# Two-layer heterogeneous graph attention with typed linears and layer normalization

A Trainium2 kernel in Tile, and a series of changes to it. Each change is traced through the code, then its result is given.

Nodes are ranked by type class and degree into blocks of 128, and each superblock holds up to `SB` = 4 blocks. On the fast path, for every block, Pool indirect DMAs gather key and value rows from `tabs[l]` into the 50-slot ring `kvr`. Vector instructions form the scores in `a`, while Vector and Scalar instructions in the generator `finished` form the softmax weights and the weighted sums. The generator `nodes` then runs the typed linear and normalization on the PE, Scalar and Vector engines. In the last layer it writes tiles `o`, whose rows `put_out` scatters to `out`; generators interleave this work in program order, and Tile derives the waits from the tile accesses and slot releases.

## The inputs

The reference program's inputs, by name, type and shape:

~~~text
x: float32 [6250, 128]
src: int32 [100000]
dst: int32 [100000]
edge_type_32: int32 [100000]
node_type_16: int32 [6250]
L0_gnn_Wk: float32 [2, 16, 128, 128]
L0_gnn_Wq: float32 [2, 16, 128, 128]
L0_gnn_Wv: float32 [2, 16, 128, 128]
L0_gnn_Wa: float32 [2, 16, 128, 128]
L0_gnn_Watt: float32 [2, 8, 32, 16, 16]
L0_gnn_Wmsg: float32 [2, 8, 32, 16, 16]
L0_gnn_pri: float32 [2, 8, 32]
L0_gnn_skip: float32 [2, 16]
L0_gnn_ln_g: float32 [2, 128]
L0_gnn_ln_b: float32 [2, 128]
L0_gnn_ff_w: float32 [128, 128]
L0_gnn_ff_b: float32 [128]
~~~

## The kernel

This version passes the check below. Parts that the changes do not touch are left out, as marked.

~~~python
from contextlib import ExitStack
import concourse.bass as bass
import concourse.tile as tile
from concourse import mybir
from concourse.bass import ds
from concourse.masks import make_identity
from concourse._compat import with_exitstack
F32 = mybir.dt.float32
BF16 = mybir.dt.bfloat16
I32 = mybir.dt.int32
AF = mybir.ActivationFunctionType
ALU = mybir.AluOpType
AX = mybir.AxisListType
PSUM = bass.MemoryType.PSUM
DRAM = bass.MemoryType.DRAM
P = 128
J = 17
BIG = 1.0e30
LN_EPS = 1e-5
SB = 4
NC = 4
BINS = P // NC
CH = 4
MOST = 8
SLOTS = 50
def bins_of_degrees(lam):
    return max(0, int(lam - 3.0 * lam ** 0.5))
def blocks_and_slots(n, lam):
    import math
    tail, p, below = [], math.exp(-lam), 0.0
    for d in range(int(20 * lam) + 60):
        tail.append(max(1.0 - below, 0.0))
        below += p
        p *= lam / (d + 1)
    low = bins_of_degrees(lam)
    def most(mean):
        return mean + 4.0 * math.sqrt(mean) + 1.0
    many = next(d for d in range(low + 1, len(tail)) if most(n * tail[d]) <= P)
    assert many - low < BINS
    deepest = max(d for d in range(len(tail)) if n * tail[d] >= 5e-4)
    of_class = [n / NC * ((1.0 if d <= low else tail[d]) - tail[many]) for d in range(many)]
    own = int((of_class[0] - 4.0 * math.sqrt(of_class[0])) // P)
    def beyond(mean, dev, room):
        u = (mean - room) / dev
        at, up = math.exp(-u * u / 2) / math.sqrt(2 * math.pi), (1 + math.erf(u / 2 ** 0.5)) / 2
        m = dev * (u * up + at)
        return m, math.sqrt(max(dev * dev * ((u * u + 1) * up + u * at) - m * m, 0.0))
    left = []
    for mean in of_class:
        m, dev = beyond(mean, math.sqrt(mean), own * P)
        some = 1.0 if m > 1e-3 else 0.0
        one = NC * m + 4.0 * math.sqrt(NC) * dev + some
        m, dev = beyond(own * P, math.sqrt(mean), mean)
        share = mean * NC / n
        two = (mean * NC + 4.0 * math.sqrt(n * share * max(1 - share, 0.0) + 1.0) - NC * own * P
               + NC * m + 4.0 * math.sqrt(NC) * dev + 1.0)
        left.append(min(one, two) if some else one)
    rest = -(-int(n - NC * own * P - n * tail[many] + 4.0 * math.sqrt(n * tail[many]) + 1.0) // P)
    def slots(counts, b):
        return max([1] + [d for d in range(1, many) if counts[d] > b * P + 0.5])
    return (many, own, [slots([most(m) for m in of_class], b) for b in range(own)], [deepest],
            [slots(left, b) for b in range(rest)])
# ... lines 63 to 94 left out
):
    nc = tc.nc
    N, D = out.shape
    NP = x.shape[0]
    NT = NP // P
    EC = src.shape[1]
    NCH = EC // J
    L, TY, _, _ = Wk.shape
    _, H, RT, HS, _ = Watt.shape
    HP = H // 2
    TG = RT // 16
    TC = TY // NC
    LOW = bins_of_degrees(P * EC / N)
    MANY, CB, own_slots, top_slots, rest_slots = blocks_and_slots(N, P * EC / N)
    KB = own_slots * NC + top_slots + rest_slots
    NB = len(KB)
    TOP0 = NC * CB * P
    REST0 = TOP0 + P
    RB = len(rest_slots)
    NR = NB * P
    KO = [sum(KB[:b]) for b in range(NB)]
    KS = sum(KB)
    PAD = P * EC + P
    STB0 = 4
    NEAR = 64
    AHEAD = 14
    assert D == P and H * HS == D and H == 8 and HS == 16 and EC % J == 0 and NP > N and L == 2
    assert max(KB) * H + P <= 512 and max(KB) <= P and min(KB) >= CH and NR >= NP and NB <= P and TY == NC * TC
    WIN = SB * P
    LO, HI = windows_of_types(N, NP - N, TY, WIN)
    WC = max(HI[t] - LO[t] for t in range(TY)) + WIN
    WB = -(-WC // P)
    keep = ctx.enter_context(tc.tile_pool(name="keep", bufs=1))
    wts = ctx.enter_context(tc.tile_pool(name="wts", bufs=1))
    dram = ctx.enter_context(tc.tile_pool(name="dram", bufs=1, space=DRAM))
    tabs = [dram.tile([NP * RT, 2 * D], F32, name=f"tab{l}") for l in range(L)]
    kvs = dram.tile([PAD, 1], I32, name="kvs")
    typed = dram.tile([NB, P], BF16, name="typed")
    xrd = dram.tile([NR, D], F32, name="xrd")
    hrd = dram.tile([NR, D], F32, name="hrd")
    qrd = [dram.tile([NR, D], F32, name=f"qrd{l}") for l in range(L)]
    ident = keep.tile([P, P], F32, name="ident")
    make_identity(nc, ident)
    ell = keep.tile([P, KS], I32, name="ell")
    neg = keep.tile([P, KS], F32, name="neg")
    degr = keep.tile([P, NB], F32, name="degr")
    nonempty = keep.tile([P, NB], F32, name="nonempty")
    start = keep.tile([P, NB], I32, name="start")
    node = keep.tile([P, NB], I32, name="node")
    row2 = keep.tile([P, TG, NB], I32, name="row2")
    alpha = keep.tile([P, L, NB], F32, name="alpha")
    beta = keep.tile([P, L, NB], F32, name="beta")
    over = keep.tile([1, 1], I32, name="over")
    deepest = keep.tile([1, 1], I32, name="deepest")
    wkqv = wts.tile([P, 3, TY, D], F32, name="wkqv")
    wq0 = wts.tile([P, TY, D], F32, name="wq0")
    wa = wts.tile([P, TY, D], F32, name="wa")
    bdk = wts.tile([P, RT, 2 * HS], F32, name="bdk")
    bdv = wts.tile([P, RT, 2 * HS], F32, name="bdv")
    prit = wts.tile([P, RT], F32, name="prit")
    gt = wts.tile([P, L, D], F32, name="gt")
    bt = wts.tile([P, L, D], F32, name="bt")
    ffw = wts.tile([P, D], F32, name="ffw")
    ffb = wts.tile([1, D], F32, name="ffb")
    one_row = wts.tile([1, P], F32, name="one_row")
    def load_typed(to, w):
        nc.scalar.dma_start(to, w.rearrange("t d o -> d t o"))
# ... lines 162 to 172 left out
    def scale_edge_weights():
        nc.vector.tensor_scalar(prit, prit, 1.0 / float(HS) ** 0.5, None, op0=ALU.mult)
        nc.vector.tensor_tensor(bdk, bdk, prit.unsqueeze(2).to_broadcast([P, RT, 2 * HS]),
                                op=ALU.mult)
    def load_first():
        load_typed(wkqv[:, 0], Wk[0])
        load_typed(wkqv[:, 1], Wv[0])
        load_edge_weights(0)
        scale_edge_weights()
# ... lines 182 to 190 left out
    def superblocks(n):
        k = -(-n // SB)
        for c in range(k):
            yield n * c // k, n * (c + 1) // k - n * c // k
    def rows(ap, i0, k):
        return ap[i0 * P:(i0 + k) * P, :].rearrange("(i p) d -> p i d", p=P)
    def masked(pool, types, ntb, hT, n):
        for t in types:
            xm = pool.tile([P, SB * P], F32, name="xm", bufs=TC)
            nc.vector.scalar_tensor_tensor(xm[:, :n], ntb[:, :n], float(t), hT[:, :n],
                                           op0=ALU.is_equal, op1=ALU.mult)
            yield t, xm
    def typed_linear(pool, types, ntb, hT, n, outs):
        types = list(types)
        for t, xm in masked(pool, types, ntb, hT, n):
            for ps, w in outs:
                nc.tensor.matmul(ps[:, :n], w[:, t, :], xm[:, :n],
                                 start=(t == types[0]), stop=(t == types[-1]))
    def transposed(nps, src_of, k):
        tr = nps.tile([P, SB * P], F32, name="nb")
        for i in range(k):
            nc.tensor.transpose(tr[:, i * P:(i + 1) * P], src_of(i), ident)
        return tr
    def table_block(pool, ps_pool, kT, vT, i, share, bufs, store, w=1):
        for tg in range(TG):
            tt = slice(tg * 16, (tg + 1) * 16)
            st = pool.tile([P, 16, 2 * D], F32, name="st", bufs=bufs)
            for half, (yT, bd) in enumerate(((kT, bdk), (vT, bdv))):
                for hp in range(0, HP, w):
                    pt = ps_pool.tile([P, w, SB * P], F32, name="tb").rearrange(
# ... lines 221 to 234 left out
    pp = prep.enter_context(tc.tile_pool(name="prep", bufs=1))
    pp2 = prep.enter_context(tc.tile_pool(name="prep2", bufs=2))
    pps = prep.enter_context(tc.tile_pool(name="prep_ps", bufs=1, space=PSUM))
    dsti = pp.tile([P, EC], I32, name="dsti")
    srci = pp.tile([P, EC], I32, name="srci")
    eti = pp.tile([P, EC], I32, name="eti")
    kvi = pp.tile([P, EC], I32, name="kvi")
    nxt = pp.tile([P, 1], I32, name="nxt")
    nti = pp.tile([P, NT], I32, name="nti")
    ntr = pp.tile([NT, P], I32, name="ntr")
# ... lines 245 to 250 left out
    coli = pp.tile([P, P], I32, name="coli")
    nc.gpsimd.iota(coli, pattern=[[1, P]], base=0, channel_multiplier=0)
    rowi = pp.tile([P, 1], I32, name="rowi")
    nc.gpsimd.iota(rowi, pattern=[[0, 1]], base=0, channel_multiplier=1)
    nodef = pp.tile([P, NT], F32, name="nodef")
    nc.gpsimd.iota(nodef, pattern=[[P, NT]], base=0, channel_multiplier=1,
                   allow_small_or_imprecise_dtypes=True)
    colf = pp.tile([P, P], F32, name="colf")
    nc.vector.tensor_copy(colf, coli)
    rowf = pp.tile([P, 1], F32, name="rowf")
    nc.vector.tensor_copy(rowf, rowi)
    ones = pp.tile([P, P], F32, name="ones")
    nc.vector.memset(ones, 1.0)
    colb = pp.tile([P, P], BF16, name="colb")
    nc.vector.tensor_copy(colb, colf)
    below = pp.tile([P, P], F32, name="below")
    nc.vector.tensor_scalar(below, colf, rowf, None, op0=ALU.is_lt)
    above = pp.tile([P, P], F32, name="above")
    nc.vector.tensor_scalar(above, colf, rowf, None, op0=ALU.is_gt)
    tp = prep.enter_context(tc.tile_pool(name="tp", bufs=2))
    tlin = prep.enter_context(tc.tile_pool(name="tlin", bufs=1, space=PSUM))
    tnb = prep.enter_context(tc.tile_pool(name="tnb", bufs=5, space=PSUM))
    above_b = pp.tile([P, P], BF16, name="above_b")
    nc.vector.tensor_copy(above_b, above)
    ones_b = pp.tile([P, P], BF16, name="ones_b")
    nc.vector.memset(ones_b, 1.0)
    units = pp.tile([P, 2, P], BF16, name="units")
    nc.scalar.copy(units[:, 0], ident)
    nc.scalar.activation(units[:, 1], ident, AF.Copy, scale=float(P))
    base_t = pp.tile([P, 2, TY], F32, name="base_t")
# ... lines 281 to 285 left out
    ntrf = pp.tile([NT, P], F32, name="ntrf")
    nc.vector.tensor_copy(ntrf, ntr)
    nt_ps = pps.tile([P, NT], F32, name="ps")
    nc.tensor.transpose(nt_ps, ntrf, ident[:NT, :NT])
    ntf = pp.tile([P, NT], F32, name="ntf")
    nc.vector.tensor_copy(ntf, nt_ps)
    nc.vector.tensor_copy(nti, ntf)
    ty1 = tp.tile([P, TY, NT], BF16, name="ty1", tag="st", bufs=STB0)
# ... lines 294 to 296 left out
    sums_t = tp.tile([P, 4, wide], F32, name="sums_t", tag="st", bufs=STB0)
    cnt_t, run_t, at_t, got_t = (sums_t[:, i] for i in range(4))
    for h in range(2):
        c_ps = tnb.tile([P, SB * P], F32, name="tb")
# ... lines 301 to 306 left out
    for h in range(2):
        b_ps = tnb.tile([P, SB * P], F32, name="tb")
# ... lines 309 to 313 left out
    place = pp.tile([P, NT], F32, name="place")
    nc.vector.tensor_reduce(place, got_t.rearrange("p (t i) -> p i t", t=TY), axis=AX.X, op=ALU.add)
    placei = pp.tile([P, NT], I32, name="placei")
    nc.vector.tensor_copy(placei, place)
    placep = pp.tile([P, 2, NT], I32, name="placep")
    nc.vector.tensor_single_scalar(placep[:, 0], placei, P - 1, op=ALU.bitwise_and)
    nc.vector.tensor_single_scalar(placep[:, 1], placei, 7, op=ALU.arith_shift_right)
    placeb = pp.tile([P, 2, NT], BF16, name="placeb")
    nc.vector.tensor_copy(placeb, placep)
    row1 = tp.tile([P, NT, P], BF16, name="row1", tag="st", bufs=STB0)
    col1 = tp.tile([P, NT, 2, NT], BF16, name="col1", tag="st", bufs=STB0)
    inv_ps = pps.tile([P, 2, NT], F32, name="ps")
# ... lines 326 to 337 left out
    inv2 = pp.tile([P, 2, NT], F32, name="inv2")
    nc.vector.tensor_copy(inv2, inv_ps)
    inv = pp.tile([P, NT], I32, name="inv")
    nc.vector.scalar_tensor_tensor(inv, inv2[:, 0], float(P), inv2[:, 1], op0=ALU.mult, op1=ALU.add)
    rows1 = pp.tile([P, TG, NT], I32, name="rows1")
    for tg in range(TG):
        nc.vector.tensor_scalar(rows1[:, tg], inv, float(TG), float(tg), op0=ALU.mult, op1=ALU.add)
    first_t = pp.tile([P, 2, TY], F32, name="first_t")
# ... lines 346 to 349 left out
    shift_t = pp.tile([P, TY], I32, name="shift_t")
    nc.vector.tensor_copy(shift_t, first_t[:, 1])
    odd_t = pp.tile([P, 2, TY], F32, name="odd_t")
# ... lines 353 to 356 left out
    odd = pp.tile([P, 1], F32, name="odd")
    nc.vector.tensor_reduce(odd, odd_t.rearrange("p a t -> p (a t)"), axis=AX.X, op=ALU.max)
    nc.vector.scalar_tensor_tensor(kvi, srci, float(RT), eti, op0=ALU.mult, op1=ALU.add)
    falls = pp.tile([P, EC], F32, name="falls", tag="lo")
    nc.vector.tensor_tensor(falls[:, :EC - 1], dsti[:, :EC - 1], dsti[:, 1:], op=ALU.is_gt)
    nc.vector.tensor_tensor(falls[:, EC - 1:], dsti[:, EC - 1:], nxt, op=ALU.is_gt)
    nfalls = pp.tile([P, 2], F32, name="nfalls")
    nc.vector.tensor_reduce(nfalls[:, 0:1], falls, axis=AX.X, op=ALU.add)
    lowest = pp.tile([P, 1], F32, name="lowest")
# ... lines 366 to 369 left out
    nf_ps = pps.tile([P, 1], F32, name="ps")
    nc.tensor.matmul(nf_ps, ones, nfalls[:, 0:1], start=True, stop=True)
    nfi = pp.tile([1, 1], I32, name="nfi")
    nc.vector.tensor_copy(nfi, nf_ps[0:1, :])
    far = pp.tile([P, 1], F32, name="far")
    nc.vector.tensor_scalar(far, nf_ps, 1.0, None, op0=ALU.min)
    deg_far = pp.tile([P, NT], F32, name="deg_far")
    nc.vector.memset(deg_far, 0.0)
    def ordered(got, deg):
        tot_ps = pps.tile([P, NT], F32, name="ps")
        nc.tensor.matmul(tot_ps, ones, deg, start=True, stop=True)
        tot = pp.tile([P, NT], F32, name="tot")
        yield
        nc.vector.tensor_copy(tot, tot_ps)
        pre_ps = pps.tile([P, NT], F32, name="ps")
        nc.tensor.matmul(pre_ps, above, deg, start=True, stop=True)
        ptr = pp.tile([P, NT], F32, name="ptr")
# ... lines 387 to 392 left out
    def degrees_any(got):
        loi = pp.tile([P, EC], I32, name="loi", tag="lo")
        hii = pp.tile([P, EC], I32, name="hii", tag="srci")
        lob = pp.tile([P, EC], BF16, name="lob", tag="eti")
        hib = pp.tile([P, EC], BF16, name="hib", tag="onehot")
# ... lines 398 to 401 left out
        deg_ps = pps.tile([P, NT], F32, name="ps")
        for c in range(NCH):
            cols = slice(c * J, (c + 1) * J)
            ol = tp.tile([P, J, P], BF16, name="ol", tag="st", bufs=STB0)
            oh = tp.tile([P, J, NT], BF16, name="oh", tag="st", bufs=STB0)
# ... lines 407 to 416 left out
    def degrees(got):
        rel = pp.tile([P, EC], F32, name="rel", tag="lo")
        nc.vector.tensor_scalar(rel, dsti, lowest, None, op0=ALU.subtract)
        nid = pp.tile([P, NEAR], I32, name="nid")
        nc.vector.tensor_scalar(nid, colf[:, :NEAR], lowest, None, op0=ALU.add)
        parts = pp.tile([P, 2, NEAR], I32, name="nidparts")
        nc.vector.tensor_single_scalar(parts[:, 0], nid, P - 1, op=ALU.bitwise_and)
        nc.vector.tensor_single_scalar(parts[:, 1], nid, 7, op=ALU.arith_shift_right)
        at = pp.tile([P, 2, NEAR], F32, name="nidat")
        nc.vector.tensor_copy(at, parts)
        yield
        near = pp.tile([P, NEAR], F32, name="near")
        same = pp.tile([P, EC], BF16, name="same_dst", tag="eti")
        deg_ps = pps.tile([P, 2, NT], F32, name="ps")
        def products(c0, ol, oh):
            for c in range(c0, c0 + SB):
                nc.tensor.matmul(deg_ps, ol[:, c - c0, :], oh[:, c - c0],
                                 start=(c == 0), stop=(c == NEAR - 1))
        ready = None
        for c0 in range(0, NEAR, SB):
# ... lines 437 to 442 left out
            neari = pp2.tile([P, SB], I32, name="neari")
            nc.vector.tensor_copy(neari, near[:, sl])
            nears = pp2.tile([P, 2, SB], I32, name="nears")
            nc.vector.tensor_single_scalar(nears[:, 0], neari, P - 1, op=ALU.bitwise_and)
            nc.vector.tensor_single_scalar(nears[:, 1], neari, 7, op=ALU.arith_shift_right)
            ol = pp2.tile([P, SB, P], BF16, name="oc")
            nc.vector.tensor_tensor(ol, at[:, 0, sl].unsqueeze(2).to_broadcast([P, SB, P]),
                                    colf.unsqueeze(1).to_broadcast([P, SB, P]), op=ALU.is_equal)
            oh = pp2.tile([P, SB, 2, NT], BF16, name="rhb")
# ... lines 452 to 464 left out
        deg = pp.tile([P, NT], F32, name="deg")
# ... lines 466 to 471 left out
    cnt = dram.tile([NP + P, 1], I32, name="cnt")
    order = dram.tile([P * EC, 2], I32, name="order")
    with tc.If(unsorted > 0):
# ... lines 475 to 478 left out
        ptri = pp.tile([P, NT], I32, name="ptri")
        nc.vector.tensor_copy(ptri, ptr)
        nc.sync.dma_start(cnt[:NP, 0].rearrange("(i p) -> p i", p=P), ptri)
        with tc.For_i(0, EC, 1) as j:
            pair = pp.tile([P, 2], I32, name="pair")
            nc.vector.tensor_copy(pair[:, 0:1], dsti[:, ds(j, 1)])
            nc.vector.tensor_copy(pair[:, 1:2], kvi[:, ds(j, 1)])
            df = pp.tile([P, 1], F32, name="df")
            nc.vector.tensor_copy(df, pair[:, 0:1])
            c0 = pp.tile([P, 1], I32, name="c0")
# ... lines 489 to 491 left out
            dr_ps = pps.tile([P, P], F32, name="ps")
            nc.tensor.transpose(dr_ps, df.to_broadcast([P, P]), ident)
            same = pp.tile([P, P], F32, name="same")
            nc.vector.tensor_scalar(same, dr_ps, df, None, op0=ALU.is_equal)
            prior = pp.tile([P, P], F32, name="prior")
            nc.vector.tensor_tensor(prior, same, below, op=ALU.mult)
            n_same = pp.tile([P, 1], F32, name="n_same")
            nc.vector.tensor_reduce(n_same, same, axis=AX.X, op=ALU.add)
            n_prior = pp.tile([P, 1], F32, name="n_prior")
            nc.vector.tensor_reduce(n_prior, prior, axis=AX.X, op=ALU.add)
            c0f = pp.tile([P, 1], F32, name="c0f")
            nc.vector.tensor_copy(c0f, c0)
            pos = pp.tile([P, 1], I32, name="pos")
            nc.vector.tensor_tensor(pos, n_prior, c0f, op=ALU.add)
            c1 = pp.tile([P, 1], I32, name="c1")
            nc.vector.tensor_tensor(c1, n_same, c0f, op=ALU.add)
            last = pp.tile([P, 1], F32, name="last")
            nc.vector.tensor_scalar(last, n_prior, 1.0, n_same, op0=ALU.add, op1=ALU.is_equal)
            spare = pp.tile([P, 1], F32, name="spare")
# ... lines 511 to 513 left out
            to = pp.tile([P, 1], I32, name="to")
# ... lines 515 to 521 left out
        both = tp.tile([P, EC, 2], I32, name="both", tag="st", bufs=STB0)
# ... lines 523 to 526 left out
    zrow = pp.tile([P, 1], I32, name="zrow")
    nc.vector.memset(zrow, 0)
    nc.sync.dma_start(kvs[P * EC:, :], zrow)
    zeros = pp.tile([P, 2 * D], F32, name="zeros")
# ... lines 531 to 534 left out
    with tc.manual_schedule(engines={mybir.EngineType.Pool}):
        def rank_order():
# ... lines 537 to 539 left out
            real = pp.tile([P, NT], F32, name="real")
            nc.vector.tensor_scalar(real, nodef, float(N), None, op0=ALU.is_lt)
            nc.vector.tensor_tensor(deg, deg, real, op=ALU.mult)
            clsi = pp.tile([P, NT], I32, name="clsi")
            nc.vector.tensor_single_scalar(clsi, nti, TC.bit_length() - 1,
                                           op=ALU.arith_shift_right)
            key = pp.tile([P, NT], F32, name="key")
# ... lines 547 to 551 left out
            none = pp.tile([P, NT], F32, name="none")
            nc.vector.tensor_scalar(none, real, -1.0, -float(NR + P), op0=ALU.add, op1=ALU.mult)
            nc.vector.tensor_tensor(key, key, none, op=ALU.add)
            keyb = pp.tile([P, NT], BF16, name="keyb")
            nc.vector.tensor_copy(keyb, key)
            def keys_of(i0, k):
                oc = pp2.tile([P, SB, P], BF16, name="oc")
                nc.vector.tensor_tensor(
                    oc[:, :k], keyb[:, i0:i0 + k].unsqueeze(2).to_broadcast([P, k, P]),
                    colb.unsqueeze(1).to_broadcast([P, k, P]), op=ALU.is_equal)
                return oc
            hist_ps = pps.tile([P, NT], F32, name="ps")
# ... lines 564 to 570 left out
            hist = pp.tile([P, NT], F32, name="hist")
            nc.vector.tensor_copy(hist, hist_ps)
            tot = pp.tile([P, 1], F32, name="ctot")
            nc.vector.tensor_reduce(tot, hist, axis=AX.X, op=ALU.add)
            same = pp.tile([P, P], F32, name="sameclass")
            sh = BINS.bit_length() - 1
            cc = pp.tile([P, 2, P], I32, name="cc")
            nc.vector.tensor_single_scalar(cc[:, 0], coli, sh, op=ALU.arith_shift_right)
            nc.vector.tensor_single_scalar(cc[:, 1], coli, BINS - 1, op=ALU.bitwise_and)
            rci = pp.tile([P, 2], I32, name="rci")
            nc.vector.tensor_single_scalar(rci[:, 0:1], rowi, sh, op=ALU.arith_shift_right)
            nc.vector.tensor_single_scalar(rci[:, 1:2], rowi, BINS - 1, op=ALU.bitwise_and)
            rc2 = pp.tile([P, 2], F32, name="rc2")
# ... lines 584 to 586 left out
            first = pp.tile([P, P], F32, name="firstkeys")
            nc.vector.tensor_tensor(first, same, above, op=ALU.mult)
            by = pp.tile([P, 1], F32, name="by")
            nc.vector.scalar_tensor_tensor(by, rc2[:, 1:2], float(NC), rcf,
                                           op0=ALU.mult, op1=ALU.add)
            prior = pp.tile([P, P], F32, name="priorkeys", tag="sameclass")
# ... lines 593 to 595 left out
            few = pp.tile([P, 1], F32, name="few")
            nc.vector.tensor_scalar(few, rc2[:, 1:2], float(BINS - 1 - (MANY - LOW)), None,
                                    op0=ALU.is_gt)
            fewer = pp.tile([P, 1], F32, name="fewer")
            nc.vector.tensor_tensor(fewer, tot, few, op=ALU.mult)
            apart = pp.tile([P, 2], F32, name="apart")
            nc.vector.tensor_tensor(apart[:, 0:1], tot, fewer, op=ALU.subtract)
            suf_ps = pps.tile([P, 1], F32, name="ps")
            nc.tensor.matmul(suf_ps, first, fewer, start=True, stop=True)
            base = pp.tile([P, NT], F32, name="base")
# ... lines 606 to 608 left out
            suf = pp.tile([P, 1], F32, name="suf")
            nc.vector.tensor_copy(suf, suf_ps)
            rest = pp.tile([P, 1], F32, name="rest")
# ... lines 612 to 614 left out
            pre_ps = pps.tile([P, 2], F32, name="ps")
            nc.tensor.matmul(pre_ps, prior, apart, start=True, stop=True)
            yield
            pre = pp.tile([P, 2], F32, name="pre")
            nc.vector.tensor_copy(pre, pre_ps)
            sum_ps = pps.tile([P, 2], F32, name="ps")
            nc.tensor.matmul(sum_ps, ones, apart, start=True, stop=True)
            own = pp.tile([P, 1], F32, name="own")
            nc.vector.scalar_tensor_tensor(own, rcf, float(CB * P), suf, op0=ALU.mult, op1=ALU.add)
            shift = pp.tile([P, 1], F32, name="shift")
# ... lines 625 to 629 left out
            shift_ps = pps.tile([P, P], F32, name="ps")
# ... lines 631 to 635 left out
            full = pp.tile([P, 1], F32, name="full")
# ... lines 637 to 639 left out
            fits = pp.tile([P, 1], F32, name="fits")
            nc.vector.tensor_scalar(fits, full, 0.0, None, op0=ALU.is_le)
            nc.tensor.matmul(shift_ps, shift.to_broadcast([P, P]), ident, start=True, stop=True)
            shifts = pp.tile([P, P], F32, name="shifts", tag="firstkeys")
# ... lines 644 to 646 left out
            basei = pp.tile([P, NT], I32, name="basei")
            nc.vector.tensor_copy(basei, base)
            bases = pp.tile([P, 2, NT], I32, name="bases")
            nc.vector.tensor_single_scalar(bases[:, 0], basei, P - 1, op=ALU.bitwise_and)
            nc.vector.tensor_single_scalar(bases[:, 1], basei, 7, op=ALU.arith_shift_right)
            basesb = pp.tile([P, 2, NT], BF16, name="basesb")
            nc.vector.tensor_copy(basesb, bases)
            yield
            rank = pp.tile([P, NT], F32, name="rank")
            move = pp.tile([P, NT], F32, name="move")
            room = pp.tile([P, NT], F32, name="past")
            for i0, k in superblocks(NT):
                oc = keys_of(i0, k)
                c_ps = pps.tile([P, SB, P], F32, name="ps")
# ... lines 661 to 666 left out
                to = pp2.tile([P, SB, P], F32, name="rl", bufs=1)
# ... lines 668 to 671 left out
                at = pp2.tile([P, SB, P], F32, name="rm", bufs=1)
# ... lines 673 to 682 left out
            ranki = pp.tile([P, NT], I32, name="ranki")
            nc.vector.tensor_copy(ranki, rank)
            parts = pp.tile([P, 2, NT], I32, name="parts")
            nc.vector.tensor_single_scalar(parts[:, 0], ranki, P - 1, op=ALU.bitwise_and)
            nc.vector.tensor_single_scalar(parts[:, 1], ranki, 7, op=ALU.arith_shift_right)
            partf = pp.tile([P, 2, NT], F32, name="partf")
            nc.vector.tensor_copy(partf, parts)
            say = pp.tile([P, NT, 4], F32, name="say")
# ... lines 691 to 694 left out
            say_ps = pps.tile([P, 4, NB], F32, name="ps")
            for i0, k in superblocks(NT):
                sl = slice(i0, i0 + k)
                ol = pp2.tile([P, SB, P], F32, name="rl", bufs=1)
# ... lines 699 to 701 left out
                oh = pp2.tile([P, SB, NB], F32, name="rh", bufs=1)
# ... lines 703 to 705 left out
                ov = pp2.tile([P, SB, 4, NB], F32, name="rv", bufs=1)
# ... lines 707 to 714 left out
            meta = pp.tile([P, 4, NB], F32, name="meta")
# ... lines 716 to 719 left out
            gap = pp.tile([P, NB], F32, name="gap")
# ... lines 721 to 727 left out
            some = pp.tile([P, NB], I32, name="some")
            nc.vector.tensor_scalar(some, meta[:, 0], -1.0, float(NP - 1),
                                    op0=ALU.add, op1=ALU.min)
            ty_ps = pps.tile([NB, P], F32, name="ps")
            nc.tensor.transpose(ty_ps, meta[:, 3], ident)
            yield
            tyr = pp.tile([NB, P], BF16, name="tyr")
# ... lines 735 to 738 left out
            for i0, k in superblocks(NB):
# ... lines 740 to 749 left out
                xr = tp.tile([P, SB, D], F32, name="xr")
# ... lines 751 to 759 left out
            onehot = pp.tile([P, NB, TY], F32, name="onehot")
# ... lines 761 to 763 left out
            for l in range(L):
                sk = pp2.tile([P, TY], F32, name="sk")
                nc.scalar.dma_start(sk, skip[l:l + 1, :].to_broadcast([P, TY]))
                nc.scalar.activation(sk, sk, AF.Sigmoid)
                oa = pp.tile([P, NB, TY], F32, name="oa", tag="srci")
# ... lines 769 to 775 left out
            room = pp.tile([P, NB], F32, name="room")
# ... lines 777 to 780 left out
            two = pp.tile([P, 2], F32, name="two")
# ... lines 782 to 785 left out
            two_ps = pps.tile([2, P], F32, name="ps")
            nc.tensor.transpose(two_ps, two, ident)
            yield
            most = pp.tile([2, 1], F32, name="most")
            nc.vector.tensor_reduce(most, two_ps, axis=AX.X, op=ALU.max)
            mt_ps = pps.tile([1, 2], F32, name="ps")
# ... lines 792 to 798 left out
        def spans(t):
            end = min(-(-(HI[t] + WIN) // P), NT)
            return LO[t] // P, end, (LO[t + 1] if t + 1 < TY else NT * P) // P
# ... lines 802 to 804 left out
        def fetch(end):
            while fetched[0] < min(end, NT):
                g = fetched[0]
                nc.gpsimd.indirect_dma_start(
                    out=ring[:, g % TY, :], out_offset=None, in_=x,
                    in_offset=bass.IndirectOffsetOnAxis(ap=inv[:, g:g + 1], axis=0))
                fetched[0] += 1
        def linears0(got, t):
# ... lines 813 to 820 left out
            hT, kT, vT = (tp.tile([P, w], F32, name=name)
# ... lines 822 to 831 left out
            for i0 in range(0, n, SB):
                k = min(SB, n - i0)
                tr = tlin.tile([P, SB * P], F32, name="l0")
# ... lines 835 to 842 left out
            for i, yT in enumerate((kT, vT)):
                ps = tlin.tile([P, SB * P], F32, name=f"l{i}")
# ... lines 845 to 868 left out
        for t in range(TY):
            b0, _, b1 = spans(t)
            beside = linears0(got, t + 1) if t + 1 < TY else iter(())
            for b in range(b0, b1):
                def store(tg, st, b=b):
                    put0(st, tg, b)
                    fetch(min(b + AHEAD, fetched[0] + 1))
                share = (1,) if stage in ("gathers", "done") else ()
                for half, _ in enumerate(table_block(tp, tnb, *got[t], b - b0, share, STB0, store)):
                    next(beside, None)
                    for _ in range(2 if half % 2 and stage is None else
                                   1 if half % 2 or stage != "gathers" else 0):
                        stage = next(ranking, "done")
            for _ in beside:
                pass
        for _ in ranking:
            pass
    prep.close()
    def arm(fast):
        puts = []
        outs_put, results = [], []
        STB = 3 if fast else 2
        room = [0]
        ep = ctx2.enter_context(tc.tile_pool(name="ep", bufs=2))
        npl = ctx2.enter_context(tc.tile_pool(name="npl", bufs=1))
        if fast:
            kvr = npl.tile([P, SLOTS, 2 * D], F32, name="kv")
        eps = npl.tile([P, 1], F32, name="eps")
        nc.vector.memset(eps, LN_EPS)
        nps = ctx2.enter_context(tc.tile_pool(name="nps", bufs=2 if fast else 5, space=PSUM))
        tps = ctx2.enter_context(tc.tile_pool(name="tps", bufs=3, space=PSUM))
        sbs = []
        if fast:
            mixed = [(NC * CB + i0, k, range(TY)) for i0, k in superblocks(1 + RB)]
            for c in range(NC):
                for i0, k in reversed(list(superblocks(CB))):
                    sbs.append((c * CB + CB - i0 - k, k, range(c * TC, (c + 1) * TC)))
                sbs += mixed[c * len(mixed) // (NC - 1):(c + 1) * len(mixed) // (NC - 1)]
        else:
            sbs = [(i0, k, range(TY)) for i0, k in superblocks(NB)]
        def types_of(i0, k):
            ntb = npl.tile([P, SB * P], BF16, name="ntb", bufs=4)
            nc.sync.dma_start(
                ntb[:, :k * P],
                typed.rearrange("b p -> (b p)")[i0 * P:(i0 + k) * P].unsqueeze(0)
                .to_broadcast([P, k * P]))
            return ntb
        def old_rows(of, i0, k, tag):
            hr = npl.tile([P, SB, D], F32, name="hr", tag=tag)
            nc.sync.dma_start(hr[:, :k], rows(of, i0, k))
            return hr
        def q_rows(ps, k, tag):
            qT = npl.tile([P, SB * P], F32, name="qT", tag="th")
            nc.scalar.copy(qT[:, :k * P], ps[:, :k * P])
            yield
            tq = transposed(nps, lambda i: qT[:, i * P:(i + 1) * P], k)
            q = ep.tile([P, SB, D], F32, name="q", tag=tag, bufs=2 if tag == "q" else 1)
            nc.scalar.copy(q[:, :k].rearrange("p i d -> p (i d)"), tq[:, :k * P])
            return q
        def queries0(got, i0, k, types):
            ntb, hr = types_of(i0, k), old_rows(xrd, i0, k, "hq")
            hT = transposed(nps, lambda i: hr[:, i, :], k)
            yield
            ps = nps.tile([P, SB * P], F32, name="nb")
            typed_linear(npl, types, ntb, hT, k * P, [(ps, wq0)])
            yield
            q = yield from q_rows(ps, k, "q")
            got.append((q, ntb))
        def queries1(got, i0, k, types):
            q = ep.tile([P, SB, D], F32, name="q")
            nc.sync.dma_start(q[:, :k], rows(qrd[1], i0, k))
            got.append((q, types_of(i0, k)))
            yield
        def edges(l):
# ... lines 943 to 946 left out
            def spread(work, gen, steps, slots):
                work.append([gen, steps / slots, 0.0])
            def tick(n):
                for of in (work, pieces):
                    if of:
                        w = of[0]
                        w[2] += w[1] * n
                        while w[2] >= 1.0:
                            w[2] -= 1.0
                            if next(w[0], of) is of:
                                of.pop(0)
                                break
            def rush(of, gen):
                while any(w[0] is gen for w in of):
                    for _ in of.pop(0)[0]:
                        pass
            def leave(n):
                for r in results:
                    r[0] -= n
                if results and results[0][0] <= 0:
                    put_out(*results.pop(0)[1])
            def slots(s):
                return sum(KB[b] for b in range(sbs[s][0], sbs[s][0] + sbs[s][1]))
            live = []
            def query(s, i):
                if l == 0:
                    return got[s][0][:, i, :], None
                pair = tps.tile([P, 2, SB * P], F32, name="tb")
                nc.scalar.copy(pair[:, 1, :D], got[s][0][:, i, :])
                return pair[:, 1, :D], pair
            def finished(s, i, chunks, kvt, used, a, pair, sums, den):
                i0, k, _ = sbs[s]
                K = KB[i0 + i]
                av = a[:, :K, :]
                nc.vector.tensor_tensor(
                    av, av, neg[:, KO[i0 + i]:KO[i0 + i] + K].unsqueeze(2)
                    .to_broadcast([P, K, H]), op=ALU.add)
                yield
                m = ep.tile([P, H], F32, name="m")
                nc.vector.tensor_reduce(m, av.rearrange("p k h -> p h k"), axis=AX.X, op=ALU.max)
                yield
                nc.vector.tensor_tensor(av, av, m.unsqueeze(1).to_broadcast([P, K, H]),
                                        op=ALU.subtract)
                w = av if l == 0 else pair[:, 1, D:D + K * H].rearrange("p (k h) -> p k h", h=H)
                nc.scalar.activation(w, av, AF.Exp)
                yield
                yield
                nc.vector.tensor_reduce(den[:, i, :], w.rearrange("p k h -> p h k"),
                                        axis=AX.X, op=ALU.add)
                if l == 0:
                    acc = ep.tile([P, CH, D], F32, name="acc", bufs=1)
                else:
                    acc = pair[:, 0].rearrange("p (k c) -> p k c", k=CH)
                late = []
                for j in range(len(chunks) + 1):
                    more = []
                    if j < len(chunks):
                        j0, j1 = chunks[j]
                        v = kvt[j][:, :, D:]
                        parts = [(0, j1 - j0)] if j else [
                            (k0, min(k0 + CH, j1 - j0)) for k0 in range(0, j1 - j0, CH)]
                        for k0, k1 in parts:
                            nc.vector.tensor_tensor(
                                (v[:, k0:k1] if j or k0 else acc[:, :k1])
                                .rearrange("p k (h d) -> p k h d", h=H),
                                v[:, k0:k1].rearrange("p k (h d) -> p k h d", h=H),
                                w[:, j0 + k0:j0 + k1, :].unsqueeze(3)
                                .to_broadcast([P, k1 - k0, H, HS]), op=ALU.mult)
                        more = [v[:, k0:min(k0 + CH, j1 - j0)]
                                for k0 in range(0 if j else CH, j1 - j0, CH)]
                        yield
                    for v in late:
                        n = v.shape[1]
                        nc.vector.tensor_tensor(acc[:, :n], v, acc[:, :n], op=ALU.add)
                    late = more
                    for r in used[:j]:
                        r[2] = True
                    yield
                nc.vector.tensor_reduce(sums[:, i, :], acc.rearrange("p k c -> p c k"),
                                        axis=AX.X, op=ALU.add)
                if i == k - 1:
                    spread(work, nodes(l, *sbs[s], sums, den, got[s][1], lambda gen: table(s, gen)),
                           36 if l else 27 + (12 if len(sbs[s][2]) > TC else 0), pace(s + 1))
            def pace(s):
                s = min(s, len(sbs) - 1)
                return slots(s) - 0.5 * KB[sbs[s][0]]
            tables = {}
            def table(s, gen):
                if gen is None:
                    if s - 2 in tables:
                        rush(pieces, tables[s - 2])
                else:
                    tables[s] = gen
                    spread(pieces, gen, 8 * sbs[s][1] + 4, (1.0 if s + 4 < len(sbs) else 0.6) * slots(min(s + 2, len(sbs) - 1)))
            before = iter(())
            q, pair = query(0, 0)
            for s, (i0, k, types) in enumerate(sbs):
# ... lines 1044 to 1047 left out
                sums = ep.tile([P, SB, D], F32, name="sums")
                den = ep.tile([P, SB, H], F32, name="den")
                for i in range(k):
                    b = i0 + i
                    K = KB[b]
                    a = ep.tile([P, max(KB), H], F32, name="a")
# ... lines 1054 to 1062 left out
                    then = []
                    def step(end=False):
                        if next(before, then) is then and not then:
                            if i + 1 < k:
                                then.append(query(s, i + 1))
                            elif asked and (end or work == [] or all(w[0] is not asked
                                                                     for w in work)):
                                rush(work, asked)
                                then.append(query(s + 1, 0))
                    for j0, j1 in chunks:
                        c = j1 - j0
                        for r in [r for r in live if r[0] < room[0] + c and r[1] > room[0]]:
                            while not r[2]:
                                next(before)
                            live.remove(r)
                        live.append([room[0], room[0] + c, False])
                        used.append(live[-1])
                        kv = kvr[:, room[0]:room[0] + c]
                        room[0] = (room[0] + c) % SLOTS
                        kvt.append(kv)
                        for j in range(j0, j1):
                            at = KO[b] + j
                            get = nc.gpsimd.indirect_dma_start(
                                out=kv[:, j - j0, :], out_offset=None, in_=tabs[l][:],
                                in_offset=bass.IndirectOffsetOnAxis(ap=ell[:, at:at + 1], axis=0))
                            if l == 1:
                                for put in puts:
                                    tc.add_manual_dep(
                                        get.ins, put.ins.name,
                                        mybir.DependencyInfo(mybir.DependencyClass.Sync,
                                                             mybir.DependencyReason.DATA),
                                        reason="rows of the table")
                                puts.clear()
                        kk = kv[:, :, :D]
                        nc.vector.tensor_tensor(
                            kk, kk, q.unsqueeze(1).to_broadcast([P, c, D]), op=ALU.mult)
                        for r in range(c):
                            if r == c // 3:
                                nc.vector.tensor_reduce(
                                    a[:, j0:j1, :], kk.rearrange("p k (h d) -> p k h d", h=H),
                                    axis=AX.X, op=ALU.add)
                            step()
                            tick(1.0)
                        leave(c / CH)
                    for _ in before:
                        pass
                    if not then:
                        step(end=True)
                    before = finished(s, i, chunks, kvt, used, a, pair, sums, den)
                    q, pair = then[0] if then else (None, None)
            for _ in before:
                pass
            while results:
                put_out(*results.pop(0)[1])
            while work or pieces:
                for of in (work, pieces, pieces, pieces):
                    if of and next(of[0][0], of) is of:
                        of.pop(0)
            while results:
                put_out(*results.pop(0)[1])
        def normalized(acc, den, i0, k):
            rd = ep.tile([P, SB, H], F32, name="rd")
# ... lines 1125 to 1130 left out
            hag = ep.tile([P, SB, D], F32, name="hag", bufs=1)
# ... lines 1132 to 1137 left out
        def rstd_of(mv, k):
            rs = npl.tile([P, SB], F32, name="rs")
            nc.scalar.activation(rs[:, :k], mv[:, :k, 1], AF.Ln, bias=eps)
            v = npl.tile([P, SB], F32, name="v")
            nc.vector.tensor_scalar(v[:, :k], mv[:, :k, 1], LN_EPS, -0.5, op0=ALU.add, op1=ALU.mult)
            yield
            nc.scalar.activation(rs[:, :k], rs[:, :k], AF.Exp, scale=-0.5)
            yield
            t = npl.tile([P, SB], F32, name="t")
            nc.vector.tensor_tensor(t[:, :k], rs[:, :k], rs[:, :k], op=ALU.mult)
            yield
            nc.vector.tensor_tensor(t[:, :k], t[:, :k], v[:, :k], op=ALU.mult)
            yield
            nc.vector.scalar_tensor_tensor(rs[:, :k], t[:, :k], 1.5, rs[:, :k],
                                           op0=ALU.add, op1=ALU.mult)
            yield
            return rs
        def stats(mv, what, k):
            bn = npl.tile([P, SB, 6], F32, name="bn")
            for i in range(k):
                nc.vector.bn_stats(bn[:, i], what(i))
            yield
            for i in range(k):
                nc.vector.bn_aggr(mv[:, i, :], bn[:, i])
            yield
        def nodes(l, i0, k, types, sums, den, ntb, table):
# ... lines 1164 to 1170 left out
            y = nps.tile([P, SB * P], F32, name="nb")
            typed_linear(npl, types, ntb, hT, n, [(y, wa)])
            yield
            th = npl.tile([P, SB * P], F32, name="th")
            nc.scalar.activation(th[:, :n], y[:, :n], AF.Tanh, scale=0.5)
            hb = npl.tile([P, SB, D], F32, name="hb")
# ... lines 1177 to 1184 left out
            hs = npl.tile([P, SB, D], F32, name="hs")
            mv = npl.tile([P, SB, 2], F32, name="mv")
# ... lines 1187 to 1206 left out
            if not last:
                if fast and i0 == sbs[0][0]:
                    scale_edge_weights()
                if fast and len(types) > TC:
                    h2 = npl.tile([P, SB * P], F32, name="h2", tag="hb")
# ... lines 1212 to 1215 left out
                    for js in ((0, 1), (2,)):
                        outs += [nps.tile([P, SB * P], F32, name="nb") for _ in js]
# ... lines 1218 to 1223 left out
                        for j in js:
                            if j < 2:
                                to = npl.tile([P, SB * P], F32, name=f"kvT{j}", bufs=2)
                                nc.scalar.copy(to[:, :n], outs[j][:, :n])
                                outs[j] = to
                elif fast:
# ... lines 1230 to 1233 left out
                    for j in range(3):
                        ps = nps.tile([P, SB * P], F32, name="nb")
# ... lines 1236 to 1240 left out
                        if j < 2:
                            to = npl.tile([P, SB * P], F32, name=f"kvT{j}", bufs=2)
                            nc.scalar.copy(to[:, :n], ps[:, :n])
                            outs[j] = to
                else:
                    outs = [nps.tile([P, SB * P], F32, name="nb") for _ in range(3)]
                    typed_linear(npl, types, ntb, hT, n, [(outs[j], wkqv[:, j]) for j in range(3)])
                    for j in range(2):
                        to = npl.tile([P, SB * P], F32, name=f"kvT{j}", bufs=2)
# ... lines 1250 to 1256 left out
            h2 = npl.tile([P, SB * P], F32, name="h2", tag="th")
            nc.scalar.copy(h2[:, :n], hT[:, :n])
            f = nps.tile([P, SB * P], F32, name="nb")
            for i in range(k):
                s = slice(i * P, (i + 1) * P)
                nc.tensor.matmul(f[:, s], h2[:, s], ffw, start=True, stop=False)
                nc.tensor.matmul(f[:, s], one_row, ffb, start=False, stop=False)
                nc.tensor.matmul(f[:, s], ident, xr[:, i, :], start=False, stop=True)
            yield
            yield from stats(mv, lambda i: f[:, i * P:(i + 1) * P], k)
            rs = yield from rstd_of(mv, k)
            o = npl.tile([P, SB * P], F32, name="o", tag="kvT0", bufs=2).rearrange(
                "p (i d) -> p i d", i=SB)
            for i in range(k):
                nc.vector.tensor_scalar(o[:, i, :], f[:, i * P:(i + 1) * P], mv[:, i, 0:1],
                                        rs[:, i:i + 1], op0=ALU.subtract, op1=ALU.mult)
                if fast and not final:
                    results.append([7 + 2 * i, (o, i0, i)])
                else:
                    put_out(o, i0, i)
        def pieces_of(i0, k, kT, vT, share):
            late = []
            def scatter(tg, st, b):
                put = nc.gpsimd.indirect_dma_start(
                    out=tabs[1].rearrange("(n t) c -> n (t c)", t=16),
                    out_offset=bass.IndirectOffsetOnAxis(ap=row2[:, tg, b:b + 1], axis=0),
                    in_=st.rearrange("p t c -> p (t c)"), in_offset=None,
                    bounds_check=NP * TG - 1, oob_is_err=False)
                if fast:
                    for other in puts:
                        tc.declare_no_dep(put.ins, other.ins, reason="rows of other nodes")
                    puts.append(put)
            def steps(gen):
                for _ in gen:
                    for _ in range(2):
                        for what in late:
                            what[0] -= 1
                        while late and late[0][0] <= 0:
                            scatter(*late.pop(0)[1])
                        yield
            for i in range(k):
                def store(tg, st, b=i0 + i):
                    late.append([3, (tg, st, b)])
                yield from steps(table_block(ep, tps, kT, vT, i, share, STB, store,
                                             2 if fast else 1))
            while late:
                yield from steps(iter((0,)))
        def put_out(o, i0, i):
            b = i0 + i
            put = nc.gpsimd.indirect_dma_start(
                out=out, out_offset=bass.IndirectOffsetOnAxis(ap=node[:, b:b + 1], axis=0),
                in_=o[:, i, :], in_offset=None, bounds_check=N - 1, oob_is_err=False)
            if fast:
                for other in outs_put:
                    tc.declare_no_dep(put.ins, other.ins, reason="rows of other nodes")
                outs_put.append(put)
        def edges_any(l):
            with tc.tile_pool(name="sp", bufs=1) as sp:
# ... lines 1315 to 1320 left out
                qa = sp.tile([P, NB, D], F32, name="qa")
                nc.sync.dma_start(qa, qrd[l].rearrange("(b p) d -> p b d", p=P))
                acc = sp.tile([P, NB, D], F32, name="sacc")
                den = sp.tile([P, NB, H], F32, name="sden")
                m = sp.tile([P, NB, H], F32, name="sm")
                left = sp.tile([P, NB], F32, name="left")
                pos = sp.tile([P, NB], I32, name="pos")
# ... lines 1328 to 1333 left out
                with tc.For_i(0, rounds, 1):
                    for b in range(NB):
                        ki = sp.tile([P, 1], I32, name="ki", bufs=2)
# ... lines 1337 to 1339 left out
                        kv = sp.tile([P, 2 * D], F32, name="skv", bufs=2)
# ... lines 1341 to 1343 left out
                        off = sp.tile([P, 1], F32, name="off", bufs=2)
# ... lines 1345 to 1347 left out
                        e = sp.tile([P, 2, H], F32, name="se", bufs=2)
                        a = sp.tile([P, H], F32, name="sa", bufs=2)
# ... lines 1350 to 1352 left out
                        mn = sp.tile([P, H], F32, name="smn", bufs=2)
# ... lines 1354 to 1377 left out
        if not fast:
            for i0, k in superblocks(NT):
                n = k * P
                hr = old_rows(x, i0, k, "hr")
                nti4 = npl.tile([P, SB * P], I32, name="nti4")
# ... lines 1383 to 1385 left out
                outs = [nps.tile([P, SB * P], F32, name="nb") for _ in range(2)]
                typed_linear(npl, range(TY), nti4, hT, n, [(outs[j], wkqv[:, j]) for j in range(2)])
                for j in range(2):
                    to = npl.tile([P, SB * P], F32, name=f"kvT{j}", bufs=2)
# ... lines 1390 to 1392 left out
                    def store(tg, st, b=i0 + i):
                        nc.sync.dma_start(
                            tabs[0].rearrange("(n g t) c -> g n (t c)", g=TG, t=16)[
                                tg, b * P:(b + 1) * P, :],
                            st.rearrange("p t c -> p (t c)"))
# ... lines 1398 to 1420 left out
_WEIGHTS = ['Wk', 'Wq', 'Wv', 'Wa', 'Watt', 'Wmsg', 'pri', 'skip', 'ln_g', 'ln_b', 'ff_w', 'ff_b']
def _padded(a, shape, fill):
    import numpy as _np
    a = _np.asarray(a)
    out = _np.full(shape, fill, a.dtype)
    out.reshape(-1)[:a.size] = a.reshape(-1)
    return out
def kernel(**inputs):
# ... lines 1429 to 1446 left out
    for name, a in given.items():
        arrays[f"in_{name}_dram"] = a
        args.append(nc.dram_tensor(f"in_{name}_dram", a.shape, mybir.dt.from_np(a.dtype),
                                   kind="ExternalInput").ap())
    args.append(nc.dram_tensor("out_0_dram", (n, d), F32, kind="ExternalOutput").ap())
# ... lines 1452 to 1456 left out
~~~

## The check

Each version is built for the chip and then run in the instruction-level simulator with its race detector on. The run must end, and the outputs must be finite and agree with the reference within bounds. A version can fail by a data race (a PSUM bank conflict among them), a semaphore race, a deadlock, NaN or inf, wrong values, a read of memory that it has not written, or a refusal by the build. The simulator fills memory that was never written with NaN and refuses most reads of bytes that still belong to an earlier tile. Tile gives a tile its slot at its first write; tiles of one tag take their slots in the order in which the code first writes them, while other ready work may be reordered; a deadlock over slots is found when the kernel is built.

## Change 1, to the kernel above

~~~diff
--- before.py
+++ after.py
@@ -23,6 +23,7 @@
 CH = 4
 MOST = 8
 SLOTS = 50
+HELD = 5 + SLOTS // CH
 def bins_of_degrees(lam):
     return max(0, int(lam - 3.0 * lam ** 0.5))
 def blocks_and_slots(n, lam):
@@ -889,6 +890,7 @@
         outs_put, results = [], []
         STB = 3 if fast else 2
         room = [0]
+        turn = [0]
         ep = ctx2.enter_context(tc.tile_pool(name="ep", bufs=2))
         npl = ctx2.enter_context(tc.tile_pool(name="npl", bufs=1))
         if fast:
@@ -963,8 +965,9 @@
             def leave(n):
                 for r in results:
                     r[0] -= n
-                if results and results[0][0] <= 0:
-                    put_out(*results.pop(0)[1])
+                for _ in range(2):
+                    if results and results[0][0] <= 0:
+                        put_out(*results.pop(0)[1])
             def slots(s):
                 return sum(KB[b] for b in range(sbs[s][0], sbs[s][0] + sbs[s][1]))
             live = []
@@ -1265,7 +1268,8 @@
             yield
             yield from stats(mv, lambda i: f[:, i * P:(i + 1) * P], k)
             rs = yield from rstd_of(mv, k)
-            o = npl.tile([P, SB * P], F32, name="o", tag="kvT0", bufs=2).rearrange(
+            turn[0] = 1 - turn[0]
+            o = npl.tile([P, SB * P], F32, name="o", tag=f"kvT{turn[0]}", bufs=2).rearrange(
                 "p (i d) -> p i d", i=SB)
             for i in range(k):
                 nc.vector.tensor_scalar(o[:, i, :], f[:, i * P:(i + 1) * P], mv[:, i, 0:1],
~~~

The change has `leave` issue up to two due results per call, alternates the output tile `o` between tags `kvT0` and `kvT1` by `turn`, and defines an unused constant `HELD`. Two things are to be checked: whether each `put_out` that `leave` issues reads a row of `o` already written, and whether the last `put_out` of each `o` precedes the first write of the tile reusing its slot.

`nodes` writes row i with `nc.vector.tensor_scalar(o[:, i, :], ...)` and only afterwards runs `results.append([7 + 2 * i, (o, i0, i)])`. `leave` subtracts `c / CH` from every entry. Its loop tests `results[0][0] <= 0` anew before each of the two pops, so an entry leaves once and in order of appending. Each `put_out` is thus written after its row, and Tile orders the pair as a read after a write.

`turn[0] = 1 - turn[0]` runs once per `o`, and both tags have `bufs=2`, so a slot returns at the fourth `o` after. One `o` comes per superblock. With four blocks the last row is held 13 units, 52 gather slots, while four superblocks at `min(KB) >= CH` have at least 64; with three blocks it is 44 against 48.

For smaller superblocks the release decides: it depends on every accessor of `o`, each put included. A put needs only its row and `node`, nothing of a later `o`, and the gathers written before it need nothing of a later `o` either, so no circle forms. Layer 0's `kvT0` and `kvT1` readers are drained by `while work or pieces:` first. `HELD` is read nowhere.

Verdict: it passes the check.

Result: the version passed the check.

## Change 2, on top of change 1

~~~diff
--- before.py
+++ after.py
@@ -1275,7 +1275,7 @@
                 nc.vector.tensor_scalar(o[:, i, :], f[:, i * P:(i + 1) * P], mv[:, i, 0:1],
                                         rs[:, i:i + 1], op0=ALU.subtract, op1=ALU.mult)
                 if fast and not final:
-                    results.append([7 + 2 * i, (o, i0, i)])
+                    results.append([HELD + 2 * i, (o, i0, i)])
                 else:
                     put_out(o, i0, i)
         def pieces_of(i0, k, kT, vT, share):
~~~

The change starts the countdown of each held result in `results` at `HELD + 2 * i`, which is 17 plus `2 * i`, instead of `7 + 2 * i`. Two things are to be checked: whether every `put_out` of an `o` is written before the later `o` that takes its slot under `kvT0` or `kvT1`, and whether the closing `while results` loops issue every result still held.

`HELD` is 5 + 50 // 4 = 17, so row 3 starts at 23 units, and `leave(c / CH)` makes a unit four gather slots: 92 slots. `o` alternates over two tags of `bufs=2`, so a slot returns at the fourth `o` after. Four full superblocks are 16 blocks, and 92 slots are 5.75 per block, more than the 4 that `min(KB) >= CH` guarantees.

The order therefore rests on the release. An `o` gives up its slot only when all its accessors are done, and every held put is one of them, wherever it is written. The put reads `o[:, i, :]`, written before `results.append`, and `node`. It waits for no later `o`, and `tc.declare_no_dep` drops the waits among puts. The gathers written before it need no later `o` either, so this longer hold can delay a later tile but closes no circle.

The first closing `while results:` pops every entry without testing its count. The loop over `work or pieces` then runs the remaining generators, which may append more. When both lists are empty nothing can append, and the second `while results:` pops the remainder. Every row is put once.

Verdict: it passes the check.

Result: the version passed the check.

## Change 3, on top of change 1

~~~diff
--- before.py
+++ after.py
@@ -23,7 +23,6 @@
 CH = 4
 MOST = 8
 SLOTS = 50
-HELD = 5 + SLOTS // CH
 def bins_of_degrees(lam):
     return max(0, int(lam - 3.0 * lam ** 0.5))
 def blocks_and_slots(n, lam):
@@ -890,7 +889,6 @@
         outs_put, results = [], []
         STB = 3 if fast else 2
         room = [0]
-        turn = [0]
         ep = ctx2.enter_context(tc.tile_pool(name="ep", bufs=2))
         npl = ctx2.enter_context(tc.tile_pool(name="npl", bufs=1))
         if fast:
@@ -1268,8 +1266,7 @@
             yield
             yield from stats(mv, lambda i: f[:, i * P:(i + 1) * P], k)
             rs = yield from rstd_of(mv, k)
-            turn[0] = 1 - turn[0]
-            o = npl.tile([P, SB * P], F32, name="o", tag=f"kvT{turn[0]}", bufs=2).rearrange(
+            o = npl.tile([P, SB * P], F32, name="o", tag="kvT0", bufs=2).rearrange(
                 "p (i d) -> p i d", i=SB)
             for i in range(k):
                 nc.vector.tensor_scalar(o[:, i, :], f[:, i * P:(i + 1) * P], mv[:, i, 0:1],
~~~

The change removes `HELD` and `turn` and gives every `o` the tag `kvT0` again, while `leave` still issues up to two due results per call. Two things are to be checked: whether every `put_out` of an `o` is written before the tile that takes its slot among the two of `kvT0`, and whether each `put_out` from `leave` reads a row of `o` already written.

With `tag="kvT0"` and `bufs=2`, a slot returns at the second `o` after. `tick` advances only `of[0]`, so the `nodes` generators finish in order, about one superblock apart. Row 3 starts at `7 + 2 * i` = 13 units, 52 gather slots. Two full superblocks are 8 blocks, so 52 slots are 6.5 per block, and `min(KB) >= CH` alone guarantees 4.

What holds without a count is the release: the slot passes on only after every accessor of the old `o`, its puts included. A put needs its own row and `node`, and nothing of the later tile, and the gathers written before it need nothing of it either, so the later `tensor_scalar` may wait but no circle forms. A second pop per call only moves puts forward. The loop `while work or pieces:` writes the last of layer 0's `kvT0` readers before the first `o`.

`results.append` stands after the row's `tensor_scalar`. Both pops in `leave` take `results[0]` under a fresh test `results[0][0] <= 0`, so each entry is put once and only after its row was written. The diff removes every line that names `turn` or `HELD`, leaving no dangling use.

Verdict: it passes the check.

Result: the version passed the check.

## Change 4, on top of change 2

~~~diff
--- before.py
+++ after.py
@@ -23,6 +23,7 @@
 CH = 4
 MOST = 8
 SLOTS = 50
+LANES = 8
 HELD = 5 + SLOTS // CH
 def bins_of_degrees(lam):
     return max(0, int(lam - 3.0 * lam ** 0.5))
@@ -895,6 +896,7 @@
         npl = ctx2.enter_context(tc.tile_pool(name="npl", bufs=1))
         if fast:
             kvr = npl.tile([P, SLOTS, 2 * D], F32, name="kv")
+        mark = npl.tile([1, 1], F32, name="mark")
         eps = npl.tile([P, 1], F32, name="eps")
         nc.vector.memset(eps, LN_EPS)
         nps = ctx2.enter_context(tc.tile_pool(name="nps", bufs=2 if fast else 5, space=PSUM))
@@ -970,7 +972,31 @@
                         put_out(*results.pop(0)[1])
             def slots(s):
                 return sum(KB[b] for b in range(sbs[s][0], sbs[s][0] + sbs[s][1]))
-            live = []
+            live, issued, pending = [], [], []
+            def by_mark(ins, gets):
+                for n, get in gets:
+                    if n + LANES <= marked[1]:
+                        tc.declare_no_dep(ins.ins, get.ins, reason="landed ahead of the mark")
+                return ins
+            def scores(kv, q, a, j0, j1, gets):
+                kk = kv[:, :, :D]
+                product = by_mark(nc.vector.tensor_tensor(
+                    kk, kk, q.unsqueeze(1).to_broadcast([P, j1 - j0, D]), op=ALU.mult), gets)
+                if gets and gets[0][0] + LANES <= marked[1]:
+                    tc.add_manual_dep(
+                        product.ins, marked[0].ins.name,
+                        mybir.DependencyInfo(mybir.DependencyClass.Sync,
+                                             mybir.DependencyReason.DATA),
+                        reason="a mark behind later gathers")
+                yield
+                nc.vector.tensor_reduce(
+                    a[:, j0:j1, :], kk.rearrange("p k (h d) -> p k h d", h=H),
+                    axis=AX.X, op=ALU.add)
+            def flush():
+                while pending:
+                    for _ in pending.pop():
+                        pass
+            marked = [None, 0]
             def query(s, i):
                 if l == 0:
                     return got[s][0][:, i, :], None
@@ -1009,12 +1035,12 @@
                         parts = [(0, j1 - j0)] if j else [
                             (k0, min(k0 + CH, j1 - j0)) for k0 in range(0, j1 - j0, CH)]
                         for k0, k1 in parts:
-                            nc.vector.tensor_tensor(
+                            by_mark(nc.vector.tensor_tensor(
                                 (v[:, k0:k1] if j or k0 else acc[:, :k1])
                                 .rearrange("p k (h d) -> p k h d", h=H),
                                 v[:, k0:k1].rearrange("p k (h d) -> p k h d", h=H),
                                 w[:, j0 + k0:j0 + k1, :].unsqueeze(3)
-                                .to_broadcast([P, k1 - k0, H, HS]), op=ALU.mult)
+                                .to_broadcast([P, k1 - k0, H, HS]), op=ALU.mult), used[j][3])
                         more = [v[:, k0:min(k0 + CH, j1 - j0)]
                                 for k0 in range(0 if j else CH, j1 - j0, CH)]
                         yield
@@ -1076,9 +1102,10 @@
                         c = j1 - j0
                         for r in [r for r in live if r[0] < room[0] + c and r[1] > room[0]]:
                             while not r[2]:
+                                flush()
                                 next(before)
                             live.remove(r)
-                        live.append([room[0], room[0] + c, False])
+                        live.append([room[0], room[0] + c, False, []])
                         used.append(live[-1])
                         kv = kvr[:, room[0]:room[0] + c]
                         room[0] = (room[0] + c) % SLOTS
@@ -1088,7 +1115,9 @@
                             get = nc.gpsimd.indirect_dma_start(
                                 out=kv[:, j - j0, :], out_offset=None, in_=tabs[l][:],
                                 in_offset=bass.IndirectOffsetOnAxis(ap=ell[:, at:at + 1], axis=0))
+                            issued[0:1] = [issued[0] + 1 if issued else 1]
                             if l == 1:
+                                used[-1][3].append((issued[0], get))
                                 for put in puts:
                                     tc.add_manual_dep(
                                         get.ins, put.ins.name,
@@ -1096,14 +1125,15 @@
                                                              mybir.DependencyReason.DATA),
                                         reason="rows of the table")
                                 puts.clear()
-                        kk = kv[:, :, :D]
-                        nc.vector.tensor_tensor(
-                            kk, kk, q.unsqueeze(1).to_broadcast([P, c, D]), op=ALU.mult)
+                        made = scores(kv, q, a, j0, j1, used[-1][3])
+                        if l == 1:
+                            marked[:] = nc.gpsimd.memset(mark, 0.0), issued[0]
+                            pending.insert(0, made)
+                            made = pending.pop() if len(pending) > 1 else iter(())
+                        next(made, None)
                         for r in range(c):
                             if r == c // 3:
-                                nc.vector.tensor_reduce(
-                                    a[:, j0:j1, :], kk.rearrange("p k (h d) -> p k h d", h=H),
-                                    axis=AX.X, op=ALU.add)
+                                next(made, None)
                             step()
                             tick(1.0)
                         leave(c / CH)
@@ -1113,6 +1143,7 @@
                         step(end=True)
                     before = finished(s, i, chunks, kvt, used, a, pair, sums, den)
                     q, pair = then[0] if then else (None, None)
+            flush()
             for _ in before:
                 pass
             while results:
~~~

In layer 1 the change defers each chunk's `scores` by one chunk, across block boundaries too, and replaces waits on older gathers by a wait on a memset of `mark`. Two things are to be checked: whether a block's last `tensor_reduce` into `a` is written before `finished` first reads `a`, and whether every gather dropped by `by_mark` has landed before its rows of `kvr` are read.

In layer 1 each chunk inserts its own `scores` in `pending` and pops the previous chunk's. The first `next(made, None)` writes the product; the one under `if r == c // 3:` writes the `tensor_reduce` into `a[:, j0:j1, :]`. For the last chunk of block b, both fall in the first chunk of block b + 1, where `before` is already `finished` of b.

Only chunk 0 writes `acc` afresh, and the closing reduce reads all `CH` = 4 columns, so that first chunk has c of at least 4 and c // 3 of at least 1. At r = 0 no reduce is written, yet `step()` runs `next(before, then)`. This emits the add on `av = a[:, :K, :]`, last columns included. The ring's `flush()` intervenes here only where the first chunk reuses slots of block b, with K + c near 50 or above. The add reads columns not yet written in this `a`, whose bytes belong to an earlier `a` of its slot.

`by_mark` drops a gather only when `n + LANES <= marked[1]`, with at least eight newer gathers written before the `memset`; younger gathers keep their waits. By the Trainium skill's page "DMA: Bandwidth & Descriptors", it is a DMA's completion semaphore that shows that its data has landed. But those waits cover `kvr` and fill no column of `a`, so the read of `a` fails whether or not the dropped gathers have landed.

Verdict: it reads memory that it has not written, or goes out of bounds.

Result: the version read memory that it had not written, or went out of bounds.

~~~text
RuntimeError: Attempt to read data for sbuf tensor a_14458 (id: 1469) accessed memory that's potentially conflicting with
  - a_12309 (line 1082, id: 1244)
~~~
